# A change to a kernel

A Trainium2 kernel in Tile for eight cores. Each change is traced through the code before it is run; then its result is given, and at the end why.

## The inputs

From the reference program:

~~~python
kernel_name = 'mk_flamingo_gated_d2_seqx_r8_2837df'
~~~

The reference program's inputs, by name, type and shape, before any split over the cores:

~~~text
x: bfloat16 [16, 256, 128]
ctx_1024: bfloat16 [16, 1601, 128]
g_xattn: bfloat16 [2]
g_ffn: bfloat16 [2]
L0_xattn_Wq: bfloat16 [128, 128]
L0_xattn_bq: bfloat16 [128]
L0_xattn_Wk: bfloat16 [128, 128]
L0_xattn_bk: bfloat16 [128]
L0_xattn_Wv: bfloat16 [128, 128]
L0_xattn_bv: bfloat16 [128]
L0_xattn_Wo: bfloat16 [128, 128]
L0_xattn_bo: bfloat16 [128]
L0_ffn_W1: bfloat16 [8, 128, 512]
L0_ffn_b1: bfloat16 [8, 512]
L0_ffn_W2: bfloat16 [8, 512, 128]
L0_ffn_b2: bfloat16 [8, 128]
L0_ffn_Wr: bfloat16 [128, 8]
L0_ffn_br: bfloat16 [8]
L1_xattn_Wq: bfloat16 [128, 128]
L1_xattn_bq: bfloat16 [128]
L1_xattn_Wk: bfloat16 [128, 128]
L1_xattn_bk: bfloat16 [128]
L1_xattn_Wv: bfloat16 [128, 128]
L1_xattn_bv: bfloat16 [128]
L1_xattn_Wo: bfloat16 [128, 128]
L1_xattn_bo: bfloat16 [128]
L1_ffn_W_qkv: bfloat16 [128, 384]
L1_ffn_b_qkv: bfloat16 [384]
L1_ffn_W_gate: bfloat16 [128, 8]
L1_ffn_b_gate: bfloat16 [8]
L1_ffn_W_experts: bfloat16 [8, 128, 128]
L1_ffn_b_experts: bfloat16 [8, 128]
~~~

## The kernel

This version passes the check below. Parts that the changes do not touch are left out, as marked.

~~~python
from concourse import mybir
import concourse.bass as bass
from contextlib import ExitStack
import numpy as np
BF = mybir.dt.bfloat16
F32 = mybir.dt.float32
I32 = mybir.dt.int32
Alu = mybir.AluOpType
Act = mybir.ActivationFunctionType
AX = mybir.AxisListType
ET = mybir.EngineType
NKEY = 1601
NKT = 13
NPAD = NKT * 128
NCH = 24
CH = [67] * 23 + [60]
HALF = 12 * 67
BIG = 1.0e15
QMAX = 4.5
KMAX = 15.5
ISQ8 = 1.0 / (8.0 ** 0.5)
def input_shard_spec():
    return {
        "x": (("core_a", "core_b", "hbm"), None, None),
        "ctx_1024": (("core_a", "core_b", "hbm"), None, None),
    }
def kernel(tc, ins, outs):
    nc = tc.nc
    PSUM = bass.MemoryType.PSUM
    out = outs[0]
    es = ExitStack()
    with (
        tc.tile_pool(name="cst", bufs=1) as cst,
        tc.tile_pool(name="wk", bufs=2) as wk,
        tc.tile_pool(name="xs", bufs=1) as xs,
        tc.tile_pool(name="sm", bufs=4) as sm,
        tc.tile_pool(name="pp", bufs=7) as pp,
        tc.tile_pool(name="psk", bufs=3, space=PSUM) as psk,
        tc.tile_pool(name="pst", bufs=3, space=PSUM) as pst,
        tc.tile_pool(name="pav", bufs=1, space=PSUM) as pav,
        tc.tile_pool(name="pms", bufs=1, space=PSUM) as pms,
    ):
        SP, AQ = nc.sync, nc.scalar
        def load(shape, src, name, eng=None):
            t = cst.tile(shape, BF, name=name)
            (eng or SP).dma_start(out=t[:], in_=src)
            return t
        r1 = lambda a: a.rearrange("(o n) -> o n", o=1)
        c1 = lambda a: a.rearrange("(n o) -> n o", o=1)
        xin = [None] * 4
        def load_x(u):
            xin[u] = load([128, 128], ins["x"][u // 2, (u % 2) * 128:(u % 2) * 128 + 128, :], f"xin{u}")
        ctxall = cst.tile([128, 2, NKT, 128], BF, name="ctxall")
# ... lines 54 to 56 left out
        def load_ctx(b):
            SP.dma_start(out=ctxn[b][:, 0:12, :], in_=ins["ctx_1024"][b, 0:1536, :].rearrange("(p t) d -> p t d", t=12))
            SP.dma_start(out=ctxn[b][0:65, 12, :], in_=ins["ctx_1024"][b, 1536:1601, :])
        wnat = {}
        def load_w(L, n, eng):
            wnat[L, n] = load([128, 128], ins[f"L{L}_xattn_{n}"][:, :], f"n{L}{n}", eng)
# ... lines 63 to 80 left out
        g_row = cst.tile([1, 4], BF, name="grow")
# ... lines 82 to 98 left out
        es.enter_context(man)
        def iota_eye(t, pattern):
            nc.gpsimd.affine_select(out=t, in_=t, pattern=pattern, compare_op=Alu.is_equal, fill=0.0, base=0, channel_multiplier=1)
        ident = cst.tile([128, 128], BF, name="ident")
        nc.gpsimd.memset(ident[:], 1.0)
        iota_eye(ident[:], [[-1, 128]])
        ones = cst.tile([128, 512], BF, name="ones")
        nc.gpsimd.memset(ones[:], 1.0)
        nhalf = cst.tile([128, 1], F32, name="nhalf")
        nc.gpsimd.memset(nhalf[:], -0.5)
        def pad_row(src, name, one):
            t = cst.tile([1, 16, 32], BF, name=name)
            nc.gpsimd.memset(t[:], 0.0)
            if one:
                nc.gpsimd.memset(t[:, :, 8:11], 1.0)
            nc.gpsimd.tensor_copy(out=t[:, :, 0:8], in_=src.rearrange("p (h r) -> p h r", r=8))
            return t
        bkp0 = pad_row(bk_row0[:], "bkp0", True)
        bqp = [pad_row(bq_row[0][:], "bqp0", False), None]
        kaug = {}
        vaug = []
        for b in range(2):
            for L in range(2):
                for hg in range(4):
                    kaug[L, b, hg] = cst.tile([128, NPAD], BF, name=f"kaug{L}{b}{hg}")
            vaug.append(cst.tile([128, NKT, 32, 9], BF, name=f"vaug{b}"))
        avbank = pav.tile([128, 4, 128], F32, name="avbank")
        avn = [0]
        def av_region():
            avn[0] += 1
            return avbank[:, avn[0] % 4, :]
        def sk_tile():
            return psk.tile([128, 512], F32, name="sk")
        def ms_tile():
            return pms.tile([128, 512], F32, name="ms")
        lock = {"ms": None}
        def get_ms():
            yield "ms"
            return ms_tile()
        def rel_ms():
            lock["ms"] = None
        wT = {}
        wvb = cst.tile([128, 2, 128], BF, name="wvb")
        wqp = [cst.tile([128, 16, 32], BF, name=f"wqp{L}") for L in range(2)]
        wkp0 = cst.tile([128, 16, 32], BF, name="wkp0")
        for t in (wkp0, wqp[0]):
            nc.vector.memset(t[:], 0.0)
        def bank(kind):
            if kind == "sk":
                return sk_tile()
            return (yield from get_ms())
        def mid(kind):
            if kind == "ms":
                yield 1.3
        def rel(kind):
            if kind == "ms":
                rel_ms()
                yield 0.3
            else:
                yield 0.0
        def w_transpose(L, n, dst, eng, padded=False, kind="sk"):
            ps = yield from bank(kind)
            nc.tensor.matmul(ps[:, 0:128], lhsT=wnat[L, n][:], rhs=ident[:], start=True, stop=True)
            yield from mid(kind)
            src = ps[:, 0:128]
            if padded:
                dst, src = dst[:, :, 0:8], src.rearrange("p (h r) -> p h r", r=8)
            evac(eng, dst, src)
            yield from rel(kind)
        def evac(eng, dst, src):
            if eng == "a":
                nc.scalar.copy(out=dst, in_=src)
            else:
                nc.vector.tensor_copy(out=dst, in_=src)
        ctxT = {}
        def ctx_transpose(b, engs, kind="sk"):
            ctxT[b] = wk.tile([128, NPAD], BF, name="ctxT", bufs=2)
            for g in range(4):
                n = 4 if g < 3 else 1
                ps = yield from bank(kind)
                for i in range(n):
                    nc.tensor.matmul(ps[:, i * 128:(i + 1) * 128], lhsT=ctxn[b][:, g * 4 + i, :], rhs=ident[:], start=True, stop=True)
                yield from mid(kind)
                evac(engs[g % len(engs)], ctxT[b][:, g * 512:g * 512 + n * 128], ps[:, 0:n * 128])
                yield from rel(kind)
        ONES2 = float(np.array([0x3F803F80], dtype=np.uint32).view(np.float32)[0])
        kdone = {0: 0, 1: 0}
        vdone = {0: 0, 1: 0}
        def k_direct(b, hg, engs):
            for g in range(4):
                ps = sk_tile()
                nc.tensor.matmul(ps[:, 0:416], lhsT=wkp0[:, hg * 4:hg * 4 + 4, :].rearrange("p h r -> p (h r)"), rhs=ctxT[b][:, g * 416:(g + 1) * 416], start=True, stop=False)
                nc.tensor.matmul(ps[:, 0:416], lhsT=bkp0[:, hg * 4:hg * 4 + 4, :].rearrange("p h r -> p (h r)"), rhs=ones[0:1, 0:416], start=False, stop=True)
                evac(engs[g % len(engs)], kaug[0, b, hg][:, g * 416:(g + 1) * 416], ps[:, 0:416])
                yield 0.0
            kdone[b] += 1
        def k_dma(L, b, engs, fill=True, kind="sk"):
            if fill:
                for hg in range(4):
                    nc.gpsimd.memset(kaug[L, b, hg][:].bitcast(F32), ONES2)
                    yield 0.3
            kT = wk.tile([128, NPAD], BF, name="kT", bufs=1)
            for g in range(4):
                ps = yield from bank(kind)
                nc.tensor.matmul(ps[:, 0:416], lhsT=wT[L, "k"][:], rhs=ctxT[b][:, g * 416:(g + 1) * 416], start=True, stop=True)
                yield from mid(kind)
                if engs[g % len(engs)] == "a":
                    nc.scalar.activation(out=kT[:, g * 416:(g + 1) * 416], in_=ps[:, 0:416], func=Act.Identity, bias=bk_col[L][:])
                else:
                    nc.vector.tensor_scalar(out=kT[:, g * 416:(g + 1) * 416], in0=ps[:, 0:416], scalar1=bk_col[L][:], scalar2=None, op0=Alu.add)
                yield from rel(kind)
            if fill:
                for hg in range(4):
                    for j in range(4):
                        h = hg * 4 + j
                        SP.dma_start(out=kaug[L, b, hg][32 * j:32 * j + 8, :], in_=kT[8 * h:8 * h + 8, :])
            if L == 0:
                yield from k_norms(b, kT, kind)
            if L == 0 and fill:
                kdone[b] = 4
        kviol = [cst.tile([16, 4], F32, name=f"kviol{b}") for b in range(2)]
        def k_norms(b, kT, kind):
            sq = wk.tile([128, NPAD], BF, name="ksq", bufs=1)
            for g in range(4):
                c = slice(g * 416, (g + 1) * 416)
                nc.gpsimd.tensor_tensor(out=sq[:, c], in0=kT[:, c], in1=kT[:, c], op=Alu.mult)
                if kind == "ms":
                    yield 2.0
                ps = yield from bank(kind)
                nc.tensor.matmul(ps[0:16, 0:416], lhsT=hsel[:], rhs=sq[:, c], start=True, stop=True)
                yield from mid(kind)
                jk = wk.tile([16, 416], BF, name="kjunk", bufs=1)
                nc.vector.tensor_scalar(out=jk[:], in0=ps[0:16, 0:416], scalar1=KMAX * KMAX, scalar2=0.0, op0=Alu.is_gt, op1=Alu.add,
                                        accum_out=kviol[b][:, g:g + 1])
                yield from rel(kind)
        def v_proj(b, engs, kind="sk"):
            nc.gpsimd.memset(vaug[b][:, :, :, 8:9], 1.0)
            for g in range(7):
                n = 2 if g < 6 else 1
                ps = yield from bank(kind)
                for i in range(n):
                    kt = g * 2 + i
                    nc.tensor.matmul(ps[:, i * 256:(i + 1) * 256], lhsT=ctxT[b][:, kt * 128:(kt + 1) * 128],
                                     rhs=wvb[:].rearrange("p l n -> p (l n)"), start=True, stop=True)
                yield from mid(kind)
                evac(engs[g % len(engs)], vaug[b][:, g * 2:g * 2 + n, :, 0:8], ps[:, 0:n * 256].rearrange("p (k h r) -> p k h r", k=n, r=8))
                vdone[b] += 1
                yield from rel(kind)
        late = {}
        def late_consts():
            sel = cst.tile([8, 8, 128], BF, name="sel")
            nc.gpsimd.memset(sel[:], 1.0)
            iota_eye(sel[:], [[-1, 8], [0, 128]])
            negid = cst.tile([128, 128], BF, name="negid")
            nc.gpsimd.tensor_scalar(out=negid[:], in0=ident[:], scalar1=-1.0, scalar2=0.0, op0=Alu.mult, op1=Alu.add)
            late.update(sel=sel, negid=negid)
            yield
            for L in range(2):
                wT[L, "o"] = cst.tile([128, 128], BF, name=f"woT{L}")
                yield from w_transpose(L, "Wo", wT[L, "o"][:], "d", kind="ms")
            nc.gpsimd.memset(wqp[1][:], 0.0)
            yield from w_transpose(1, "Wq", wqp[1][:], "d", True, kind="ms")
            bqp[1] = pad_row(bq_row[1][:], "bqp1", False)
            cat = []
            for L in range(2):
# ... lines 264 to 266 left out
                t = cst.tile([1, 128], BF, name=f"cat{L}")
                nc.vector.tensor_tensor(out=t[:], in0=ps[0:1, 0:128], in1=bo_row[L][:], op=Alu.add)
                rel_ms()
                cat.append(t)
                yield
            ps = yield from get_ms()
            nc.tensor.matmul(ps[:, 0:4], lhsT=ones[0:1, 0:128], rhs=g_row[:], start=True, stop=True)
            yield 1.0
            tg = cst.tile([128, 4], F32, name="tg")
# ... lines 276 to 279 left out
        def self_consts():
            sq_p = cst.tile([128, 16, 32], BF, name="sqp")
            sk_p = cst.tile([128, 16, 32], BF, name="skp")
            for t, o in ((sq_p, 0), (sk_p, 128)):
                nc.gpsimd.memset(t[:], 0.0)
                nc.gpsimd.tensor_copy(out=t[:, :, 0:8], in_=Wqkv[:, o:o + 128].rearrange("p (h r) -> p h r", r=8))
                yield
            late.update(sq_p=sq_p, sk_p=sk_p, sbq=pad_row(bqkv[:, 0:128], "sbq", False), sbk=pad_row(bqkv[:, 128:256], "sbk", True))
            yield
        hsel = cst.tile([128, 16], BF, name="hsel")
        nc.gpsimd.memset(hsel[:], 1.0)
        for base, cm, op in ((0, 1, Alu.is_ge), (7, -1, Alu.is_ge)):
            nc.gpsimd.affine_select(out=hsel[:], in_=hsel[:], pattern=[[-8 * cm, 16]], compare_op=op, fill=0.0, base=base, channel_multiplier=cm)
        ssel = cst.tile([128, 4], BF, name="ssel")
        nc.gpsimd.memset(ssel[:], 1.0)
        for base, cm, op in ((0, 1, Alu.is_ge), (7, -1, Alu.is_ge)):
            nc.gpsimd.affine_select(out=ssel[:], in_=ssel[:], pattern=[[-32 * cm, 4]], compare_op=op, fill=0.0, base=base, channel_multiplier=cm)
        def layernorm_T(x, res):
            st = sm.tile([128, 6], F32, name="lnst")
            nc.vector.bn_stats(out=st[:], in_=x[:])
            yield 0.3
            mv = sm.tile([128, 2], F32, name="lnmv")
            nc.vector.bn_aggr(out=mv[:], in_=st[:])
            yield 0.3
            rs = sm.tile([128, 1], F32, name="lnrs")
            ve = sm.tile([128, 1], F32, name="lnve")
            nc.gpsimd.tensor_scalar(out=ve[:], in0=mv[:, 1:2], scalar1=1e-5, scalar2=1.0, op0=Alu.add, op1=Alu.mult)
            nc.gpsimd.tensor_tensor(out=rs[:], in0=ve[:], in1=nhalf[:], op=Alu.pow)
            yield 3.0
            xn = wk.tile([128, 128], F32, name="lnxn", bufs=3)
            nc.vector.tensor_scalar(out=xn[:], in0=x[:], scalar1=mv[:, 0:1], scalar2=rs[:], op0=Alu.subtract, op1=Alu.mult)
            yield 0.3
            hl = wk.tile([128, 2, 128], BF, name="lnhl", bufs=3)
            nc.vector.tensor_copy(out=hl[:, 0, :], in_=xn[:])
            yield 0.3
            nc.vector.tensor_tensor(out=hl[:, 1, :], in0=xn[:], in1=hl[:, 0, :], op=Alu.subtract)
            yield 0.3
            ps = yield from get_ms()
            for i in range(2):
                nc.tensor.matmul(ps[:, i * 128:(i + 1) * 128], lhsT=hl[:, i, :], rhs=ident[:], start=True, stop=True)
            yield 1.2
            xT = wk.tile([128, 2, 128], BF, name="xT", bufs=6)
            nc.vector.tensor_copy(out=xT[:].rearrange("p a n -> p (a n)"), in_=ps[:, 0:256])
            rel_ms()
            res["xT"] = xT
            yield 0.4
        def q_proj(xT, wp, bp, nm, res):
# ... lines 327 to 334 left out
            qa = wk.tile([128, 4, 128], BF, name=nm, bufs=2)
            nc.vector.tensor_scalar(out=qa[:].rearrange("p a n -> p (a n)"), in0=ps[:], scalar1=ISQ8, scalar2=None, op0=Alu.mult)
            rel_ms()
            res["qa"] = qa
            yield 0.4
        def norm_out(av, o_sb, hg):
            rc = sm.tile([128, 4, 1], F32, name="rc")
            nc.vector.reciprocal(out=rc[:], in_=av[:, :, 8:9])
            nc.vector.tensor_tensor(out=o_sb[:, hg * 4:hg * 4 + 4, :], in0=av[:, :, 0:8],
                                    in1=rc[:].to_broadcast([128, 4, 8]), op=Alu.mult)
        Tz = []
        for i in range(3):
            t = cst.tile([128, 4, 32], BF, name=f"Tz{i}")
            nc.gpsimd.memset(t[:], 0.0)
            Tz.append(t)
        tzn = [0]
        def strip_T(nt):
            T = Tz[tzn[0] % 3]
            tzn[0] += 1
            eng = nc.gpsimd
            eng.tensor_copy(out=T[:, :, 8:9], in_=nt[:])
            r1_ = sm.tile([128, 4, 1], F32, name="r1_")
            eng.tensor_tensor(out=r1_[:], in0=nt[:], in1=T[:, :, 8:9], op=Alu.subtract)
            eng.tensor_copy(out=T[:, :, 9:10], in_=r1_[:])
            eng.tensor_tensor(out=T[:, :, 10:11], in0=r1_[:], in1=T[:, :, 9:10], op=Alu.subtract)
            return T
        def strip_rows(nt, ndst, dst_add, ps):
            T = strip_T(nt)
            nc.tensor.matmul(ps[:, 0:128], lhsT=T[:].rearrange("p h r -> p (h r)"), rhs=ident[:], start=True, stop=True)
            nc.vector.tensor_tensor(out=ndst, in0=ps[:, 0:128], in1=dst_add, op=Alu.add)
        class Pipe:
            def __init__(self):
                self.q = []
            def push(self, it):
                self.q.append(it)
                self._advance()
            def _advance(self):
                q = self.q
                n = len(q) - 1
                for off, st in ((2, "M"), (0, "A"), (1, "B"), (2, "C"), (5, "E"), (7, "F")):
                    k = n - off
                    if k >= 0 and q[k] is not None and st not in q[k]["did"]:
                        self._stage(q[k], st)
                while len(q) > 8:
                    q.pop(0)
            def flush(self):
                for _ in range(8):
                    self.push(None)
                self.q = []
            def _stage(self, it, st):
                it["did"].add(st)
                w = it["w"]
                mode = it["mode"]
                if st == "M":
                    if mode == "act":
                        nc.tensor.matmul(it["ps"][:, 0:w], lhsT=late["negid"][:], rhs=it["e"][:, 0:w], start=False, stop=True, skip_group_check=True)
                elif st == "A":
                    it["ps"] = pst.tile([128, 512], F32, name="st")
                    it["A"](it["ps"])
                elif st == "B":
                    ps = it["ps"]
                    if mode == "gelu":
                        it["p"] = pp.tile([128, 512], BF, name="h", bufs=8)
                        nc.scalar.activation(out=it["p"][:], in_=ps[:], func=Act.Gelu_apprx_tanh)
                        it["done"](it["p"])
                        return
                    it["p"] = pp.tile([128, 512], BF, name="p")
                    if mode == "plain":
                        nc.scalar.activation(out=it["p"][:, 0:w], in_=ps[:, 0:w], func=Act.Exp)
                    elif mode == "act":
                        it["e"] = pp.tile([128, 512], BF, name="pd", bufs=3)
                        nc.scalar.activation(out=it["e"][:, 0:w], in_=ps[:, 0:w], func=Act.Relu, scale=-BIG)
                    elif mode == "dve":
                        it["e"] = pp.tile([128, 512], BF, name="pd", bufs=3)
                        nc.scalar.activation(out=it["e"][:, 0:w], in_=ps[:, 0:w], func=Act.Exp)
                    else:
                        it["e"] = pp.tile([128, 512], F32, name="pe", bufs=2)
                        nc.scalar.activation(out=it["e"][:, 0:w], in_=ps[:, 0:w], func=Act.Exp)
                elif st == "C":
# ... lines 414 to 416 left out
                    elif mode == "dve":
                        nc.vector.scalar_tensor_tensor(out=p[:, 0:w], in0=ps[:, 0:w], scalar=0.0, in1=e[:, 0:w], op0=Alu.is_ge, op1=Alu.mult)
                    elif mode == "pool":
                        m = pp.tile([128, 512], BF, name="pm", bufs=2)
                        nc.gpsimd.tensor_scalar(out=m[:, 0:w], in0=e[:, 0:w], scalar1=1.0, scalar2=1.0, op0=Alu.is_ge, op1=Alu.mult)
                        nc.gpsimd.tensor_tensor(out=p[:, 0:w], in0=e[:, 0:w], in1=m[:, 0:w], op=Alu.mult)
                elif mode == "gelu":
                    return
                elif st == "E":
                    it["E"](it["p"])
                elif it.get("done"):
                    it["done"]()
        pipe = Pipe()
        COST = {"plain": 1.0, "act": 2.0, "dve": 1.0, "pool": 1.0, "gelu": 1.3}
        def group_items(L, b, hg, qa, o_sb, modes, done):
            av = {}
            def mkA(j, kts):
                def A(ps):
                    for i, kt in enumerate(kts):
                        nc.tensor.matmul(ps[:, i * 128:(i + 1) * 128], lhsT=kaug[L, b, hg][32 * j:32 * j + 11, kt * 128:(kt + 1) * 128],
                                         rhs=qa[32 * j:32 * j + 11, :], start=True, stop=True, tile_position=(32 * j, 0))
                return A
            def mkE(j, kts):
                def E(p):
                    if not av:
                        av["t"] = av_region()
                    a = av["t"][:, 0:36].rearrange("p (h r) -> p h r", r=9)
                    for i, kt in enumerate(kts):
                        kk = 65 if kt == 12 else 128
                        nc.tensor.matmul(a[:, j, :], lhsT=p[0:kk, i * 128:(i + 1) * 128],
                                         rhs=vaug[b][0:kk, kt, L * 16 + hg * 4 + j, :], start=(kt == 0), stop=(kt == 12))
                return E
            def fin():
                norm_out(av["t"][:, 0:36].rearrange("p (h r) -> p h r", r=9), o_sb, hg)
                if done:
                    done()
            def need(hg, bi):
                return lambda: kdone[b] > hg and (vdone[b] == 7 or (hg == 0 and bi < 5))
            for bi in range(16):
                j = bi // 4
                kts = list(range(bi % 4 * 4, min(bi % 4 * 4 + 4, NKT)))
                yield dict(A=mkA(j, kts), E=mkE(j, kts), w=len(kts) * 128, mode=modes[bi], did=set(), need=None if L else need(hg, bi), done=fin if bi == 15 else None)
        class Bg:
            def __init__(self):
                self.chains = []
                self.src = []
                self.t = 0.0
                self.act = 0.0
                self.held = None
            def add(self, gen, first=False):
                c = dict(g=gen, at=self.t, ms=False)
                if first:
                    self.chains.insert(0, c)
                else:
                    self.chains.append(c)
            def item(self):
                if self.held is not None:
                    it, self.held = self.held, None
                    return it
                while self.src:
                    try:
                        return next(self.src[0])
                    except StopIteration:
                        self.src.pop(0)
                return None
# ... lines 482 to 501 left out
            def pump(self):
                while self.act < self.t:
# ... lines 504 to 511 left out
                    if it != "nop" and it.get("need") and not it["need"]():
                        self.held = it
                        self.act = self.t
                        return
                    if it == "nop":
                        pipe.push(None)
# ... lines 518 to 523 left out
            def drain(self, pred):
                idle = 0
                t0 = self.t
                while not pred():
                    assert self.t < t0 + 400.0
                    if self.tick():
                        idle = 0
                    else:
                        self.t += 0.3
                        idle += 1
                        assert idle < 1000
                    self.pump()
        bg = Bg()
        def o_proj(o_sb, L, x, gi, nm, res):
            ps = yield from get_ms()
            nc.tensor.matmul(ps[:, 0:128], lhsT=o_sb[:].rearrange("p h r -> p (h r)"), rhs=ident[:], start=True, stop=True)
            yield 1.0
            oT = wk.tile([128, 128], BF, name="oT")
            nc.vector.tensor_copy(out=oT[:], in_=ps[:, 0:128])
            yield 0.3
            nc.tensor.matmul(ps[:, 128:256], lhsT=oT[:], rhs=wT[L, "o"][:], start=True, stop=False)
            nc.tensor.matmul(ps[:, 128:256], lhsT=ones[0:1, 0:128], rhs=late["cat"][L][:], start=False, stop=True)
            yield 1.2
            xo = xs.tile([128, 128], F32, name=nm)
            nc.vector.scalar_tensor_tensor(out=xo[:], in0=ps[:, 128:256], scalar=late["tg"][:, gi:gi + 1], in1=x[:], op0=Alu.mult, op1=Alu.add)
            rel_ms()
            res["x"] = xo
            yield 0.3
        def route(xT, W, brow, renorm, res):
            ps = yield from get_ms()
            nc.tensor.matmul(ps[:, 0:8], lhsT=xT[:, 0, :], rhs=W[:], start=True, stop=False)
            nc.tensor.matmul(ps[:, 0:8], lhsT=xT[:, 1, :], rhs=W[:], start=False, stop=False)
            nc.tensor.matmul(ps[:, 0:8], lhsT=ones[0:1, 0:128], rhs=brow[:], start=False, stop=True)
            yield 1.2
            s = sm.tile([128, 8], F32, name="rts")
# ... lines 559 to 561 left out
            m8 = sm.tile([128, 8], F32, name="rtm")
            nc.vector.max(out=m8[:], in_=s[:])
            yield 0.2
            ng = sm.tile([128, 1], F32, name="rtn")
            nc.vector.tensor_scalar(out=ng[:], in0=m8[:, 0:1], scalar1=-1.0, scalar2=None, op0=Alu.mult)
            yield 0.3
            e = sm.tile([128, 8], F32, name="rte")
            su = sm.tile([128, 1], F32, name="rtu")
            nc.scalar.activation(out=e[:], in_=s[:], func=Act.Exp, bias=ng[:], accum_out=None if renorm else su[:])
            yield 2.0
            w = sm.tile([128, 8], F32, name="rtw")
            nc.vector.scalar_tensor_tensor(out=w[:], in0=s[:], scalar=m8[:, 1:2], in1=e[:], op0=Alu.is_ge, op1=Alu.mult,
                                           accum_out=su[:] if renorm else None)
            yield 0.2
            ri = sm.tile([128, 1], F32, name="rti")
            nc.vector.reciprocal(out=ri[:], in_=su[:])
            yield 0.2
            wn = sm.tile([128, 8], F32, name="rtwn")
# ... lines 580 to 582 left out
        def combine(y, w, eg, acc, nm):
            for ee in range(4):
                e = eg * 4 + ee
                a2 = wk.tile([128, 128], F32, name=nm, bufs=4)
# ... lines 587 to 595 left out
        def ffn0(x1, u, res):
            r = {}
            yield from layernorm_T(x1, r)
            xT = r["xT"]
            sel = late["sel"]
            while late.get("ffn"):
                yield 0.5
            late["ffn"] = True
            hs = []
            def items():
                yield "nop"
                yield "nop"
                for e in range(8):
                    def A(ps, e=e):
                        for c in range(4):
                            o = ps[:, c * 128:(c + 1) * 128]
                            nc.tensor.matmul(o, lhsT=W1[:, e, c * 128:(c + 1) * 128], rhs=xT[:, 0, :], start=True, stop=False)
                            nc.tensor.matmul(o, lhsT=b1r[:, c * 128:(c + 1) * 128], rhs=sel[:, e, :], start=False, stop=True)
                    yield dict(A=A, E=None, w=512, mode="gelu", did=set(), done=hs.append)
            bg.src.insert(1, items())
            yield from route(xT, Wr, brr, True, r)
            w = r["w"]
            acc = None
            for eg in range(2):
                while len(hs) < 4 * eg + 4:
                    yield 0.5
                y = yield from get_ms()
                for ee in range(4):
                    e = eg * 4 + ee
                    o = y[:, ee * 128:(ee + 1) * 128]
                    for c in range(4):
                        nc.tensor.matmul(o, lhsT=hs[e][:, c * 128:(c + 1) * 128], rhs=W2[:, e, c, :], start=(c == 0), stop=False)
                    nc.tensor.matmul(o, lhsT=sel[:, e, :], rhs=b2r[:], start=False, stop=True)
                yield 2.0
                acc = yield from combine(y, w, eg, acc, "facc")
            late["ffn"] = False
            x2 = xs.tile([128, 128], F32, name=f"x2_{u}")
            nc.vector.scalar_tensor_tensor(out=x2[:], in0=acc[:], scalar=late["tg"][:, 2:3], in1=x1[:], op0=Alu.mult, op1=Alu.add)
            res["x2"] = x2
            yield 0.3
        def scores_q(b, hg, j, qa, qr, L=1, ps=None):
            ps = ps or sk_tile()
            n = 402 if qr < 3 else 395
            nc.tensor.matmul(ps[:, 0:n], lhsT=qa[32 * j:32 * j + 8, :], rhs=kaug[L, b, hg][32 * j:32 * j + 8, qr * 402:qr * 402 + n],
                             start=True, stop=True, tile_position=(32 * j, 0))
            return ps, n
        def final_chain(cand, M, j):
            nc.vector.max(out=cand[:, j, 72:80], in_=cand[:, j, 72:192])
            yield
            cur = cand[:, j, 0:80]
            for r in range(4):
                nc.vector.max(out=M[:, j, r * 8:r * 8 + 8], in_=cur)
                yield
                if r < 3:
                    nx = wk.tile([128, 80], F32, name=f"mr{r}", bufs=2)
                    nc.vector.match_replace(out=nx[:], in_to_replace=M[:, j, r * 8:r * 8 + 8], in_values=cur, imm_value=-3.0e38)
                    cur = nx[:]
                    yield
        def exact_head(b, hg, j, qa, M, bank):
            sx = ctxall[:].rearrange("p b t d -> p (b t d)").bitcast(F32)[:, 0:NKEY]
            for qr in range(4):
                ps, n = scores_q(b, hg, j, qa, qr, 1, bank)
                nc.vector.tensor_copy(out=sx[:, qr * 402:qr * 402 + n], in_=ps[:, 0:n])
            for r in range(4):
                nc.vector.max(out=M[:, j, r * 8:r * 8 + 8], in_=sx)
                if r < 3:
                    nc.vector.match_replace(out=sx, in_to_replace=M[:, j, r * 8:r * 8 + 8], in_values=sx, imm_value=-3.0e38)
        def group_end(g):
            cand, M, hg, qa = g["cand"], g["M"], g["hg"], g["qa"]
            cm = sm.tile([128, 4, 1], F32, name="cm")
            nc.vector.tensor_reduce(out=cm[:], in_=cand[:, :, 168:192], axis=AX.X, op=Alu.max)
            yield 0.3
            c2 = sm.tile([128, 4, 1], F32, name="c2")
            nc.vector.tensor_tensor(out=c2[:], in0=cm[:], in1=cand[:, :, 79:80], op=Alu.max)
            yield 0.3
            fl = sm.tile([128, 4, 1], BF, name="fl")
# ... lines 672 to 680 left out
            fi = sm.tile([1, 8], I32, name="fi")
# ... lines 682 to 684 left out
            with tc.If(rv > 0):
                for j in range(4):
                    rj = nc.values_load(fi[0:1, j:j + 1], min_val=0, max_val=128)
                    with tc.If(rj > 0):
                        exact_head(g["b"], hg, j, qa[:, hg, :], M, ps)
            rel_ms()
            m = M[:, :, 0:1]
            t = M[:, :, 31:32]
            at = sm.tile([128, 4, 1], F32, name="at")
            nc.vector.scalar_tensor_tensor(out=at[:], in0=t, scalar=-1.0, in1=t, op0=Alu.mult, op1=Alu.max)
            yield 0.1
            d = sm.tile([128, 4, 1], F32, name="d")
            nc.vector.tensor_tensor(out=d[:], in0=m, in1=t, op=Alu.subtract)
            yield 0.1
            mm = sm.tile([128, 4, 1], F32, name="mm")
            nc.vector.tensor_scalar(out=mm[:], in0=m, scalar1=-1.0, scalar2=60.0, op0=Alu.mult, op1=Alu.add)
            yield 0.1
            e1 = sm.tile([128, 4, 1], F32, name="e1")
            nc.vector.scalar_tensor_tensor(out=e1[:], in0=d[:], scalar=2.0 ** -17, in1=t, op0=Alu.mult, op1=Alu.subtract)
            yield 0.2
            e2 = sm.tile([128, 4, 1], F32, name="e2")
            nc.vector.scalar_tensor_tensor(out=e2[:], in0=at[:], scalar=2.0 ** -20, in1=e1[:], op0=Alu.mult, op1=Alu.add)
            yield 0.2
            nt = sm.tile([128, 4, 1], F32, name="nt")
            nc.vector.tensor_tensor(out=nt[:], in0=e2[:], in1=mm[:], op=Alu.min)
            T = strip_T(nt)
            yield 3.0
            ps = yield from get_ms()
            nc.tensor.matmul(ps[:, 0:128], lhsT=T[:].rearrange("p h r -> p (h r)"), rhs=ident[:], start=True, stop=True)
            yield 1.2
            q2 = wk.tile([128, 128], BF, name="q2", bufs=6)
            nc.vector.tensor_tensor(out=q2[:], in0=ps[:, 0:128], in1=qa[:, hg, :], op=Alu.add)
            rel_ms()
            u = g["u"]
            bg.src.append(group_items(1, g["b"], hg, q2[:], o1[u], MT if u == 3 else MD, l1_done(u, hg)))
            yield
        def norm_count(qa, n, lim, acc):
            sq = wk.tile([128, 512], BF, name="gsq", bufs=2)
            nc.gpsimd.tensor_tensor(out=sq[:, 0:n], in0=qa, in1=qa, op=Alu.mult)
            yield 3.0
            ps = yield from get_ms()
            nc.tensor.matmul(ps[0:4, 0:n], lhsT=ssel[:], rhs=sq[:, 0:n], start=True, stop=True)
            yield 1.2
            jk = wk.tile([4, 512], BF, name="gjunk", bufs=1)
            nc.vector.tensor_scalar(out=jk[:, 0:n], in0=ps[0:4, 0:n], scalar1=lim * lim, scalar2=0.0, op0=Alu.is_gt, op1=Alu.add, accum_out=acc)
            rel_ms()
            yield 0.3
        def guard_flag(parts):
            ps = yield from get_ms()
            tot = sum(t.shape[1] for t, _ in parts)
            i = 0
            for t, p in parts:
                for c in range(t.shape[1]):
                    nc.tensor.matmul(ps[0:1, 0:1], lhsT=t[:, c:c + 1], rhs=onesf[0:p, 0:1], start=(i == 0), stop=(i == tot - 1))
                    i += 1
            yield 1.2
            fi = sm.tile([1, 1], I32, name="gfi")
            nc.vector.tensor_scalar(out=fi[:], in0=ps[0:1, 0:1], scalar1=1000.0, scalar2=None, op0=Alu.min)
            yield 1.5
            return nc.values_load(fi[0:1, 0:1], min_val=0, max_val=1000), ps
        onesf = cst.tile([128, 1], F32, name="onesf")
        nc.gpsimd.memset(onesf[:], 1.0)
        def l0_guard(b, qa):
            qv = sm.tile([4, 1], F32, name="qv")
            yield from norm_count(qa[:].rearrange("p a n -> p (a n)"), 512, QMAX, qv[:])
            rv, bank = yield from guard_flag([(qv, 4), (kviol[b], 16)])
            with tc.If(rv > 0):
                for hg in range(4):
                    mx = sm.tile([128, 4, 1], F32, name="gmx")
                    for j in range(4):
                        c4 = sm.tile([128, 4], F32, name="gc4")
                        for qr in range(4):
                            ps, n = scores_q(b, hg, j, qa[:, hg, :], qr, 0, bank)
                            nc.vector.tensor_reduce(out=c4[:, qr:qr + 1], in_=ps[:, 0:n], axis=AX.X, op=Alu.max)
                        nc.vector.tensor_reduce(out=mx[:, j, :], in_=c4[:], axis=AX.X, op=Alu.max, negate=True)
                    strip_rows(mx, qa[:, hg, :], qa[:, hg, :], bank)
            rel_ms()
        def self_guard(qs, ks):
            cnt = sm.tile([4, 4], F32, name="scnt")
# ... lines 764 to 767 left out
            with tc.If(rv > 0):
                for hg in range(4):
                    for qt in range(2):
                        mx = sm.tile([128, 4, 1], F32, name="gmx")
# ... lines 772 to 778 left out
        def self_ffn(b, x3, mine):
# ... lines 780 to 784 left out
            qs = wk.tile([128, 4, 256], BF, name="sqs", bufs=1)
            ks = wk.tile([128, 4, 256], BF, name="sks", bufs=1)
            va = wk.tile([128, 2, 16, 9], BF, name="sva", bufs=1)
# ... lines 788 to 808 left out
            ao = [wk.tile([128, 16, 8], F32, name=f"ao{i}", bufs=1) for i in range(2)]
# ... lines 810 to 814 left out
                        def A(ps):
                            for kt in range(2):
                                nc.tensor.matmul(ps[:, kt * 256:(kt + 1) * 256], lhsT=ks[32 * j:32 * j + 11, hg, kt * 128:(kt + 1) * 128],
                                                 rhs=qs[32 * j:32 * j + 11, hg, :], start=True, stop=True, tile_position=(32 * j, 0))
                        def E(p):
                            if not av:
                                av["t"] = av_region()
                            a = av["t"][:, 0:72].rearrange("p (q h r) -> p q h r", q=2, r=9)
                            for qt in range(2):
                                for kt in range(2):
                                    nc.tensor.matmul(a[:, qt, j, :], lhsT=p[:, kt * 256 + qt * 128:kt * 256 + qt * 128 + 128],
                                                     rhs=va[:, kt, hg * 4 + j, :], start=(kt == 0), stop=(kt == 1))
                        def fin():
                            a = av["t"][:, 0:72].rearrange("p (q h r) -> p q h r", q=2, r=9)
                            for qt in range(2):
                                norm_out(a[:, qt], ao[qt], hg)
                            state["n"] += 1
# ... lines 832 to 838 left out
            for i in range(2):
                r = {}
                yield from route(xT[i], Wg, bgr, False, r)
                w = r["w"]
                acc = None
                for eg in range(2):
                    y = yield from get_ms()
# ... lines 846 to 850 left out
                    yield 1.5
                    acc = yield from combine(y, w, eg, acc, "facc")
                xe = wk.tile([128, 128], F32, name=f"xe{i}", bufs=1)
                nc.vector.scalar_tensor_tensor(out=xe[:], in0=acc[:], scalar=late["tg"][:, 3:4], in1=x3[i][:], op0=Alu.mult, op1=Alu.add)
                accs.append(xe)
                yield
            while state["n"] < 4:
                yield
            for i in range(2):
                nc.vector.scalar_tensor_tensor(out=mine[:, i, :], in0=ao[i][:].rearrange("p h r -> p (h r)"), scalar=late["tg"][:, 3:4],
                                               in1=accs[i][:], op0=Alu.mult, op1=Alu.add)
            fin_self[b] = True
            yield
        PL = ["plain"] * 16
        MD = (["act", "pool", "act", "act"] + ["act", "act", "pool", "act"]) * 2
        MT = (["dve", "pool", "act", "act"] + ["act", "dve", "act", "dve"]) * 2
        qa1 = {}
        x2s = {}
        x3s = {}
        fin_self = [False, False]
        mine = cst.tile([128, 2, 2, 128], BF, name="mine")
        every = cst.tile([128, 8, 2, 2, 128], BF, name="every")
        def l0_attn(u, qa):
            o_sb = wk.tile([128, 16, 8], BF, name="o_sb", bufs=2)
            def tail():
                r = {}
                while "tg" not in late:
                    yield
                yield from o_proj(o_sb, 0, xin[u], 0, f"x1_{u}", r)
                yield from ffn0(r["x"], u, r)
                x2s[u] = r["x2"]
                yield from layernorm_T(r["x2"], r)
                yield from q_proj(r["xT"], wqp[1], bqp[1], "qa1", r)
                qa1[u] = r["qa"]
            def done():
                bg.add(tail())
            for hg in range(4):
                yield from group_items(0, u // 2, hg, qa[:, hg, :], o_sb, PL, done if hg == 3 else None)
        def l0_start(u, first=False):
            r = {}
            while u > 1 and "done" not in late:
                yield
            yield from layernorm_T(xin[u], r)
            yield from q_proj(r["xT"], wqp[0], bqp[0], "qa0", r)
            yield from l0_guard(u // 2, r["qa"])
            bg.src.insert(1, l0_attn(u, r["qa"]))
            yield
        o1 = {}
        gdone = {}
        def l1_done(u, hg):
            def f():
                gdone[u, hg] = True
                if hg == 3:
                    def tail():
                        r = {}
                        yield from o_proj(o1[u], 1, x2s[u], 1, f"x3_{u}", r)
                        x3s[u] = r["x"]
                        if u % 2 == 1:
                            yield from self_ffn(u // 2, [x3s[u - 1], x3s[u]], mine[:, u // 2])
                    bg.add(tail())
            return f
        def run(gen):
            for _ in gen:
                pass
        run(w_transpose(0, "Wk", wkp0[:], "a", True))
        run(w_transpose(0, "Wq", wqp[0][:], "d", True))
        wT[0, "k"] = cst.tile([128, 128], BF, name="wkT0")
        run(w_transpose(0, "Wk", wT[0, "k"][:], "a"))
        run(ctx_transpose(0, "da"))
        r0 = {}
        ln0 = layernorm_T(xin[0], r0)
        for _ in range(3):
            next(ln0)
        run(k_dma(0, 0, "ad", fill=False))
        run(ln0)
        run(q_proj(r0["xT"], wqp[0], bqp[0], "qa0", r0))
        run(l0_guard(0, r0["qa"]))
        run(w_transpose(0, "Wv", wvb[:, 0, :], "d"))
        run(w_transpose(1, "Wv", wvb[:, 1, :], "d"))
        run(k_direct(0, 0, "ad"))
        vg = v_proj(0, "d")
        bg.src.append(l0_attn(0, r0["qa"]))
        def startup_chain():
            for hg in range(1, 4):
# ... lines 935 to 939 left out
            wT[1, "k"] = cst.tile([128, 128], BF, name="wkT1")
# ... lines 941 to 949 left out
            yield from self_consts()
            late["done"] = True
        next(vg)
        next(vg)
        bg.add(startup_chain())
        bg.add(l0_start(1))
        bg.drain(lambda: 0 in qa1)
        assert "sk_free" in late
        slots = [(u, hg, j) for u in range(4) for hg in range(4) for j in range(4)]
        groups = {}
        pre = []
        nxt = [0]
        def prefetch(upto):
            while nxt[0] < min(upto, 256):
                s, qr = divmod(nxt[0], 4)
                u, hg, j = slots[s]
                if u not in qa1:
                    bg.drain(lambda: u in qa1)
                if j == 0 and qr == 0:
                    groups[u, hg] = dict(b=u // 2, hg=hg, u=u, qa=qa1[u], cand=wk.tile([128, 4, 192], F32, name="cand"),
                                         M=wk.tile([128, 4, 32], F32, name="M", bufs=3))
                    if hg == 0:
                        o1[u] = wk.tile([128, 16, 8], BF, name="o_sb1")
                pre.append(scores_q(u // 2, hg, j, qa1[u][:, hg, :], qr)[0])
                nxt[0] += 1
        chain = iter(())
        for s, (u, hg, j) in enumerate(slots):
            if j == 0 and (u, hg) in ((0, 2), (1, 2)):
                bg.add(l0_start(u + 2))
            for qr in range(4):
                prefetch(4 * s + qr + 3)
                g = groups[u, hg]
                ps = pre.pop(0)
                cv = g["cand"][:, j, :].rearrange("p (r c) -> p r c", c=NCH)
                o = 0
                for c in range(qr * 6, qr * 6 + 6):
                    nc.vector.max(out=cv[:, :, c], in_=ps[:, o:o + CH[c]])
                    bg.t += 0.135
                    o += CH[c]
                    if c % 2 == 1:
                        if next(chain, 0) is None:
                            bg.t += 0.152
                        bg.tick()
                        bg.pump()
            for _ in chain:
                pass
            chain = final_chain(g["cand"], g["M"], j)
            if j == 3:
                last = g
                def end(g=last, ch=chain):
                    while not g.get("sel"):
                        yield 0.5
                    yield from group_end(g)
                bg.add(end(), True)
            elif j == 0 and s > 0:
                last["sel"] = True
        for _ in chain:
# ... lines 1007 to 1019 left out
~~~

## The check

Each version is built for the chip and then run in the instruction-level simulator with its race detector on. The run must end, and the outputs must be finite and agree with the reference within bounds. A version can fail by a data race, a semaphore race, a deadlock, NaN or inf, wrong values, a read of memory that it has not written, or a refusal by the build. The simulator fills memory that was never written with NaN and refuses most reads of bytes that still belong to an earlier tile. Tile gives a tile its slot at its first write; tiles of one tag take their slots in the order in which the code first writes them, while other ready work may be reordered; a deadlock over slots is found when the kernel is built.

## Change 1, to the kernel above

~~~diff
--- before.py
+++ after.py
@@ -172,7 +172,7 @@
                 nc.vector.tensor_copy(out=dst, in_=src)
         ctxT = {}
         def ctx_transpose(b, engs, kind="sk"):
-            ctxT[b] = wk.tile([128, NPAD], BF, name="ctxT", bufs=2)
+            ctxT[b] = wk.tile([128, NPAD], BF, name="ctxT", bufs=1)
             for g in range(4):
                 n = 4 if g < 3 else 1
                 ps = yield from bank(kind)
@@ -218,17 +218,17 @@
                 kdone[b] = 4
         kviol = [cst.tile([16, 4], F32, name=f"kviol{b}") for b in range(2)]
         def k_norms(b, kT, kind):
-            sq = wk.tile([128, NPAD], BF, name="ksq", bufs=1)
             for g in range(4):
                 c = slice(g * 416, (g + 1) * 416)
-                nc.gpsimd.tensor_tensor(out=sq[:, c], in0=kT[:, c], in1=kT[:, c], op=Alu.mult)
+                sq = wk.tile([128, 512], BF, name="sq", bufs=2)
+                nc.gpsimd.tensor_tensor(out=sq[:, 0:416], in0=kT[:, c], in1=kT[:, c], op=Alu.mult)
                 if kind == "ms":
                     yield 2.0
                 ps = yield from bank(kind)
-                nc.tensor.matmul(ps[0:16, 0:416], lhsT=hsel[:], rhs=sq[:, c], start=True, stop=True)
+                nc.tensor.matmul(ps[0:16, 0:416], lhsT=hsel[:], rhs=sq[:, 0:416], start=True, stop=True)
                 yield from mid(kind)
-                jk = wk.tile([16, 416], BF, name="kjunk", bufs=1)
-                nc.vector.tensor_scalar(out=jk[:], in0=ps[0:16, 0:416], scalar1=KMAX * KMAX, scalar2=0.0, op0=Alu.is_gt, op1=Alu.add,
+                jk = wk.tile([16, 512], BF, name="junk", bufs=1)
+                nc.vector.tensor_scalar(out=jk[:, 0:416], in0=ps[0:16, 0:416], scalar1=KMAX * KMAX, scalar2=0.0, op0=Alu.is_gt, op1=Alu.add,
                                         accum_out=kviol[b][:, g:g + 1])
                 yield from rel(kind)
         def v_proj(b, engs, kind="sk"):
@@ -290,6 +290,10 @@
         nc.gpsimd.memset(hsel[:], 1.0)
         for base, cm, op in ((0, 1, Alu.is_ge), (7, -1, Alu.is_ge)):
             nc.gpsimd.affine_select(out=hsel[:], in_=hsel[:], pattern=[[-8 * cm, 16]], compare_op=op, fill=0.0, base=base, channel_multiplier=cm)
+        gsel = cst.tile([128, 4], BF, name="gsel")
+        nc.gpsimd.memset(gsel[:], 1.0)
+        for base, cm, op in ((0, 1, Alu.is_ge), (31, -1, Alu.is_ge)):
+            nc.gpsimd.affine_select(out=gsel[:], in_=gsel[:], pattern=[[-32 * cm, 4]], compare_op=op, fill=0.0, base=base, channel_multiplier=cm)
         ssel = cst.tile([128, 4], BF, name="ssel")
         nc.gpsimd.memset(ssel[:], 1.0)
         for base, cm, op in ((0, 1, Alu.is_ge), (7, -1, Alu.is_ge)):
@@ -362,6 +366,13 @@
             T = strip_T(nt)
             nc.tensor.matmul(ps[:, 0:128], lhsT=T[:].rearrange("p h r -> p (h r)"), rhs=ident[:], start=True, stop=True)
             nc.vector.tensor_tensor(out=ndst, in0=ps[:, 0:128], in1=dst_add, op=Alu.add)
+        bmask = cst.tile([128, 4, 1], BF, name="bmask")
+        nc.gpsimd.tensor_copy(out=bmask[:].rearrange("p a o -> p (a o)"), in_=gsel[:])
+        def expand(q, nm, bufs):
+            z = wk.tile([128, 4, 128], BF, name=nm, bufs=bufs)
+            nc.gpsimd.tensor_tensor(out=z[:], in0=q.rearrange("p (o n) -> p o n", o=1).to_broadcast([128, 4, 128]),
+                                    in1=bmask[:].to_broadcast([128, 4, 128]), op=Alu.mult)
+            return z
         class Pipe:
             def __init__(self):
                 self.q = []
@@ -428,13 +439,13 @@
                     it["done"]()
         pipe = Pipe()
         COST = {"plain": 1.0, "act": 2.0, "dve": 1.0, "pool": 1.0, "gelu": 1.3}
-        def group_items(L, b, hg, qa, o_sb, modes, done):
+        def group_items(L, b, hg, qz, o_sb, modes, done):
             av = {}
             def mkA(j, kts):
                 def A(ps):
                     for i, kt in enumerate(kts):
-                        nc.tensor.matmul(ps[:, i * 128:(i + 1) * 128], lhsT=kaug[L, b, hg][32 * j:32 * j + 11, kt * 128:(kt + 1) * 128],
-                                         rhs=qa[32 * j:32 * j + 11, :], start=True, stop=True, tile_position=(32 * j, 0))
+                        nc.tensor.matmul(ps[:, i * 128:(i + 1) * 128], lhsT=kaug[L, b, hg][:, kt * 128:(kt + 1) * 128],
+                                         rhs=qz[:, j, :], start=True, stop=True)
                 return A
             def mkE(j, kts):
                 def E(p):
@@ -544,7 +555,7 @@
             nc.tensor.matmul(ps[:, 128:256], lhsT=oT[:], rhs=wT[L, "o"][:], start=True, stop=False)
             nc.tensor.matmul(ps[:, 128:256], lhsT=ones[0:1, 0:128], rhs=late["cat"][L][:], start=False, stop=True)
             yield 1.2
-            xo = xs.tile([128, 128], F32, name=nm)
+            xo = xs.tile([128, 128], F32, name=nm, bufs=2 if L == 0 else 4)
             nc.vector.scalar_tensor_tensor(out=xo[:], in0=ps[:, 128:256], scalar=late["tg"][:, gi:gi + 1], in1=x[:], op0=Alu.mult, op1=Alu.add)
             rel_ms()
             res["x"] = xo
@@ -712,21 +723,22 @@
             ps = yield from get_ms()
             nc.tensor.matmul(ps[:, 0:128], lhsT=T[:].rearrange("p h r -> p (h r)"), rhs=ident[:], start=True, stop=True)
             yield 1.2
-            q2 = wk.tile([128, 128], BF, name="q2", bufs=6)
+            q2 = wk.tile([128, 128], BF, name="q2", bufs=2)
             nc.vector.tensor_tensor(out=q2[:], in0=ps[:, 0:128], in1=qa[:, hg, :], op=Alu.add)
             rel_ms()
             u = g["u"]
-            bg.src.append(group_items(1, g["b"], hg, q2[:], o1[u], MT if u == 3 else MD, l1_done(u, hg)))
+            q2z = expand(q2[:], "q2z", 4)
+            bg.src.append(group_items(1, g["b"], hg, q2z, o1[u], MT if u == 3 else MD, l1_done(u, hg)))
             yield
         def norm_count(qa, n, lim, acc):
-            sq = wk.tile([128, 512], BF, name="gsq", bufs=2)
+            sq = wk.tile([128, 512], BF, name="sq", bufs=2)
             nc.gpsimd.tensor_tensor(out=sq[:, 0:n], in0=qa, in1=qa, op=Alu.mult)
             yield 3.0
             ps = yield from get_ms()
             nc.tensor.matmul(ps[0:4, 0:n], lhsT=ssel[:], rhs=sq[:, 0:n], start=True, stop=True)
             yield 1.2
-            jk = wk.tile([4, 512], BF, name="gjunk", bufs=1)
-            nc.vector.tensor_scalar(out=jk[:, 0:n], in0=ps[0:4, 0:n], scalar1=lim * lim, scalar2=0.0, op0=Alu.is_gt, op1=Alu.add, accum_out=acc)
+            jk = wk.tile([16, 512], BF, name="junk", bufs=1)
+            nc.vector.tensor_scalar(out=jk[0:4, 0:n], in0=ps[0:4, 0:n], scalar1=lim * lim, scalar2=0.0, op0=Alu.is_gt, op1=Alu.add, accum_out=acc)
             rel_ms()
             yield 0.3
         def guard_flag(parts):
@@ -871,12 +883,15 @@
         mine = cst.tile([128, 2, 2, 128], BF, name="mine")
         every = cst.tile([128, 8, 2, 2, 128], BF, name="every")
         def l0_attn(u, qa):
+            nxt = expand(qa[:, 0, :], "qz0", 3)
+            return l0_items(u, qa, nxt)
+        def l0_items(u, qa, nxt):
             o_sb = wk.tile([128, 16, 8], BF, name="o_sb", bufs=2)
             def tail():
                 r = {}
                 while "tg" not in late:
                     yield
-                yield from o_proj(o_sb, 0, xin[u], 0, f"x1_{u}", r)
+                yield from o_proj(o_sb, 0, xin[u], 0, "x1", r)
                 yield from ffn0(r["x"], u, r)
                 x2s[u] = r["x2"]
                 yield from layernorm_T(r["x2"], r)
@@ -885,7 +900,10 @@
             def done():
                 bg.add(tail())
             for hg in range(4):
-                yield from group_items(0, u // 2, hg, qa[:, hg, :], o_sb, PL, done if hg == 3 else None)
+                qz = nxt
+                if hg < 3:
+                    nxt = expand(qa[:, hg + 1, :], "qz0", 3)
+                yield from group_items(0, u // 2, hg, qz, o_sb, PL, done if hg == 3 else None)
         def l0_start(u, first=False):
             r = {}
             while u > 1 and "done" not in late:
@@ -903,7 +921,7 @@
                 if hg == 3:
                     def tail():
                         r = {}
-                        yield from o_proj(o1[u], 1, x2s[u], 1, f"x3_{u}", r)
+                        yield from o_proj(o1[u], 1, x2s[u], 1, "x3", r)
                         x3s[u] = r["x"]
                         if u % 2 == 1:
                             yield from self_ffn(u // 2, [x3s[u - 1], x3s[u]], mine[:, u // 2])
@@ -959,6 +977,11 @@
         groups = {}
         pre = []
         nxt = [0]
+        qzs = {}
+        def qz1(u, hg):
+            if (u, hg) not in qzs:
+                qzs[u, hg] = expand(qa1[u][:, hg, :], "qz1", 3)
+            return qzs[u, hg]
         def prefetch(upto):
             while nxt[0] < min(upto, 256):
                 s, qr = divmod(nxt[0], 4)
@@ -970,7 +993,15 @@
                                          M=wk.tile([128, 4, 32], F32, name="M", bufs=3))
                     if hg == 0:
                         o1[u] = wk.tile([128, 16, 8], BF, name="o_sb1")
-                pre.append(scores_q(u // 2, hg, j, qa1[u][:, hg, :], qr)[0])
+                if j == 0 and qr == 0:
+                    nh = (u, hg + 1) if hg < 3 else (u + 1, 0)
+                    qz1(u, hg)
+                    if nh[0] in qa1:
+                        qz1(*nh)
+                ps = sk_tile()
+                n = 402 if qr < 3 else 395
+                nc.tensor.matmul(ps[:, 0:n], lhsT=qz1(u, hg)[:, j, :], rhs=kaug[1, u // 2, hg][:, qr * 402:qr * 402 + n], start=True, stop=True)
+                pre.append(ps)
                 nxt[0] += 1
         chain = iter(())
         for s, (u, hg, j) in enumerate(slots):
~~~

### Trace

**Step 1. Hunks, in order.**
- `ctxT`: wk tag from 2 slots to 1.
- `k_norms`: `ksq` [128,1664] replaced by tag `sq` [128,512], 2 slots; `kjunk` becomes `junk` [16,512].
- `gsel` [128,4], built on Pool by memset and two selects.
- `bmask` [128,4,1], and `expand`, a Pool multiply into a [128,4,128] bf16 tile.
- `group_items`: contraction over 11 rows with a tile position becomes contraction over all 128 rows of `kaug`, moving `qz[:, j, :]`.
- `o_proj`: names `x1` (2 slots) and `x3` (4 slots).
- `group_end`: `q2` from 6 to 2 slots, new `q2z` with 4.
- `norm_count`: `gsq`, `gjunk` become `sq`, `junk`.
- `l0_attn` becomes a plain function with `l0_items`; tag `qz0`, 3 slots.
- `prefetch`: scores through `qz1`, 3 slots, full contraction into `sk`.

**Step 2. ctxT with one slot.** `ctx_transpose(1)` writes its first columns only once every reader of `ctxT[0]` is finished. Readers of batch 0 are `k_dma(0, 0, ...)`, `k_direct(0, ...)`, `v_proj(0, "d")`, and a layer-1 `k_dma` for batch 0. The first is run before `startup_chain`; the rest are driven inside it, and the order there is left out. A single generator would cycle only if a batch-0 reader followed `ctx_transpose(1)`. The printed lines show no such reader, so the point stays open with no fault shown.

**Step 3. The sq tag.** `c` is 416 wide and `sq[:, 0:416]` is both written and read, so no unwritten column reaches the matmul. Could two slots deadlock against the single `ms` bank? Each chain writes `sq`, yields, then takes `ms`. With `k_norms` and one `norm_count` alive, each holds one slot; after its matmul the slot returns before that chain asks again. A third holder would be needed, and `l0_start` for u > 1 waits on `"done" not in late`. Two live holders fit two slots. The calls in `self_guard` are left out.

**Step 4. junk.** It is written only by `tensor_scalar`, at the moment `ms` is held, and never read. Ranges are `jk[:, 0:416]` on 16 rows and `jk[0:4, 0:n]` on 4; both lie in [16,512] and match their PSUM inputs in shape.

**Step 5. The mask.** First select keeps p − 32i ≥ 0; second keeps 31 − p + 32i ≥ 0. For i = 0 this leaves partitions 0–31, for i = 3 partitions 96–127. `bmask` copies that before any `expand`. In `expand` the inputs are [128,1,128] and [128,4,1], both broadcast to [128,4,128], all in SBUF. The Trainium skill (GPSIMD Engine Reference) bars Pool only from PSUM; `qa`, `q2` and `bmask` are SBUF tiles.

**Step 6. Do the added rows spoil the product?** For j = 1 the moving operand is zero outside partitions 32–63, so other heads add 0 × kaug. That needs every kaug row finite. `k_direct` evacuates all 128 rows for all 1664 columns. `k_dma` with `fill` sets the whole tile to bf16 1.0 through `ONES2` and then overwrites rows 32j to 32j+7.

Inside the 32 rows, rows 11–31 now also count. `wqp` tiles are zeroed and only `dst[:, :, 0:8]` is filled; `pad_row(..., False)` is zero outside 0:8. Thus the projected q should be zero in rows 8–31; the matmuls of `q_proj` are left out. `Tz` is zeroed and `strip_T` touches 8 to 10 only. The product of rows 11–31 is 0 × 1 or 0 × 0. Values hold.

**Step 7. Selection scores.** Formerly 8 rows; now rows 8–31 of `qa1` enter as zeros, multiplied by kaug ones. Columns run to 3·402 + 395 = 1601, all written. `exact_head` still uses `scores_q` with 8 rows: same sum apart from rounding, and `e1`, `e2` carry a margin of 2^-17 and 2^-20 terms. A wide disagreement does not arise.

**Step 8. qz1 slots.** At (0,0) tiles for (0,0) and (0,1) are made. At (0,1), (0,2) takes the third slot. At (0,2), (0,3) needs the slot of (0,0), whose 16 score matmuls are already in the code. At (0,3), (1,0) is made only if `nh[0] in qa1`, otherwise at its own start after the drain. At the last, nh = (4,0), and 4 is never in `qa1`. Two live, three slots: closed by `if (u, hg) not in qzs`.

**Step 9. qz0 slots.** u0: hg0 is expanded on the call, hg1 when the first item is drawn. If `l0_start(1)` then calls `l0_attn`, live tiles are u0h0, u0h1, u1h0. u0h2 takes the place of u0h0, whose matmul stages may still lag in `Pipe`. Does any of them depend on u0h2? Stage A of each u0h0 item is issued in `push` before the next draw, so no reader of u0h0 follows. Two waiting starts beside an active one would need four. u1 must be in `qa1` before slots of u = 1 begin, and `l0_start(3)` is added at (1,2); only u2 and u3 can overlap then, needing three. At hg = 3 no expand is made and `qz = nxt` is the tile from hg = 2.

**Step 10. x1 and x3.** u2's `x1` needs u0's released: its last reader is the write of `x2`, before `qa1[0]`, which the first drain awaits. u3's needs u1's, done before (1,0) scores, and `l0_start(3)` comes at (1,2). `x3` has four tiles for four writes.

**Step 11. q2 and q2z.** `q2` now has only one reader, `expand`, so `q2` #3 waits for expand #1. The fifth `q2z` waits for all items of group 1. If five groups are pending in `bg.src`, expand #5 precedes those items in code. Is that a cycle? Items of group 1 read `kaug`, `q2z` #1, `st`, `p`, `avbank`; none reads `q2z` #5, so their data alone close none. The `ms` bank is held up when `q2` #7 waits for expand #5, thus for group 1. Formerly `q2` #7 waited for group 1 directly with six slots: 2 + 4 = 6 gives the same point of blocking. What differs is expand #5 and #6 waiting earlier on Pool, beside the `tc.If` of the next `group_end`. If the scheduler must place that expand before the `If`, five pending groups would close a cycle. How far `pump` lets groups pile up is in left-out lines, so this is a risk, not a finding.

**Step 12. PSUM and space.** Full-array matmuls replace row tiles, so no two row tiles share a bank there. Added bytes per partition: 3072 + 4096 + 3072 = 10240 and small masks. Freed: 3328 (ctxT) + 3328 (ksq) + 832 (kjunk) + 1024 (q2) + 1024 (x1) = 9536. Net growth is about 0.7 KiB; the total cannot be formed from the printed lines.

**Step 13. Weighing.** No certain fault was met. The riskiest new access is the 128-row read of `kaug`, closed by the `ONES2` fill and the zeroed `wqp` and `Tz`. Residual risks are slot cycles over `q2z` or the single `ctxT`, then space. The forecast is that the version passes, with deadlock as the likeliest alternative.

Verdict before the run: it passes the check (chance of passing: 66 in 100).

### Result

The version passed the check.

## Why change 1 passed

A near version deadlocked:

~~~text
concourse.bass_interp.DeadlockException: Deadlock detected!
Tile ms_12678 (needed by I-12679, InstMatmult from kernel.py::688) is waiting for a slot of tag 'ms' (without tag= or offset=, a tile's tag is its name) of pool 'pms' (bufs=1); all of that tag's slots are held by ms_12586.
Tile x3_12674 (needed by I-12675, InstTensorScalarPtr from kernel.py::559) is waiting for a slot of tag 'x3' (without tag= or offset=, a tile's tag is its name) of pool 'xs' (bufs=2); all of that tag's slots are held by x3_10251, x3_8019.
If the tiles on a line above must be live at the same time, raise bufs= for their tag or give some of them another tag.
[cut]
~~~

From that version to this one (the hunks that bear on the fault; 3 others are left out):

~~~diff
--- before.py
+++ after.py
@@ -556,5 +556,5 @@
             nc.tensor.matmul(ps[:, 128:256], lhsT=ones[0:1, 0:128], rhs=late["cat"][L][:], start=False, stop=True)
             yield 1.2
-            xo = xs.tile([128, 128], F32, name=nm, bufs=2)
+            xo = xs.tile([128, 128], F32, name=nm, bufs=2 if L == 0 else 4)
             nc.vector.scalar_tensor_tensor(out=xo[:], in0=ps[:, 128:256], scalar=late["tg"][:, gi:gi + 1], in1=x[:], op0=Alu.mult, op1=Alu.add)
             rel_ms()
~~~

The riskiest place is `xo = xs.tile([128, 128], F32, name=nm, bufs=2 if L == 0 else 4)`. The change gives all four layer-1 outputs one tag, `x3`; in the kernel before it, `f"x3_{u}"` gave each its own. `o_proj` writes `xo` while it still holds the only `ms` bank: the write reads `ps[:, 128:256]`, and `rel_ms()` follows.

A pair of x3 tiles stays live until late in `self_ffn`, which reads `in1=x3[i][:]` only after `route` and `y = yield from get_ms()`. Those need `ms` in turn.

With `bufs=2`, the near version's message shows x3_12674 waiting on x3_10251 and x3_8019, and ms_12678 waiting on ms_12586. Likely x3_8019 and x3_10251 are those of u = 0 and 1, x3_12674 that of u = 2, and ms_12586 the bank its `o_proj` holds. The pair is freed only by `self_ffn` work whose `ms` tiles come later in code order, so nothing moves.

With four slots for four writes no x3 write ever waits. Two suffice for `x1`: u0's is done before `qa1[0]` and u1's before `qa1[1]`, ahead of `l0_start(2)` and `l0_start(3)`.

The deciding rule, from the code and the message: a tile written under the single `ms` bank must not wait for a reader that itself needs an `ms` tile later in code order.

On a chip. No chip run of this version is shown, and a pass in the simulator leaves that open.

The trace in hindsight. The forecast was right. Step 10 decided it: "`x3` has four tiles for four writes" closes the tag that deadlocked in the near version, though the trace does not name the cycle through `ms`.

Step 2 is false where it says "the rest are driven inside it": `run(k_direct(0, 0, "ad"))` and two `next(vg)` calls run before `bg.add(startup_chain())`. Steps 3 and 4 are also false where they put every such chain on `ms`: `run(k_dma(0, 0, "ad", fill=False))` keeps the default `kind="sk"`, so batch 0's `k_norms` writes `sq` and `junk` with an `sk` bank and takes no `ms`; the outcome does not turn on it.

Its `ctxT` doubt rested on left-out `startup_chain`, step 3's holder count on left-out `self_guard`, and step 11's pile-up on left-out `pump`. The pass settles that the build found no cycle over `ctxT`, `sq` or `q2z`, and that space sufficed. Step 12's recount holds: 10240 added, 9536 freed, 704 bytes net.

To carry over. When tiles with names of their own are merged under one tag, check whether the write that may wait for a slot holds a single PSUM bank that the slot's remaining readers still need; if so, give the tag a slot for every tile that can be live.
